# A change to a kernel

A Trainium2 kernel in raw Bass for eight cores. Each change is traced through the code before it is run; then its result is given, and at the end why.

## The inputs

From the reference program:

~~~python
kernel_name = 'mk_seq_postln_d1_jaxref_1024_7f197d'
~~~

The reference program's inputs, by name, type and shape, before any split over the cores:

~~~text
L0_attn_x: float32 [8, 2048, 1024]
L0_attn_W_qkv: float32 [3072, 1024]
L0_attn_b_qkv: float32 [3072]
L0_attn_W_gate: float32 [1024, 1024]
L0_attn_b_gate: float32 [1024]
L0_ffn_wqkv: float32 [2, 1024, 1536]
L0_ffn_q_scale: float32 [2, 64]
L0_ffn_k_scale: float32 [2, 64]
L0_ffn_wo: float32 [2, 512, 1024]
L0_ffn_ln_g: float32 [2, 1024]
L0_ffn_ln_b: float32 [2, 1024]
L0_ffn_w1: float32 [2, 1024, 5460]
L0_ffn_b1: float32 [2, 5460]
L0_ffn_w2: float32 [2, 2730, 1024]
L0_ffn_b2: float32 [2, 1024]
~~~

## The kernel

This version passes the check below. Parts that the changes do not touch are left out, as marked.

~~~python
import numpy as np
import ml_dtypes
from contextlib import ExitStack
import concourse.bass as bass
import concourse.mybir as mybir
from concourse.alu_op_type import AluOpType as OP
from concourse.bass_utils import run_bass_kernel_spmd
F32 = mybir.dt.float32
BF16 = mybir.dt.bfloat16
FP16 = mybir.dt.float16
AX = mybir.AxisListType
AF = mybir.ActivationFunctionType
BB = ml_dtypes.bfloat16
T, D, DJ = 2048, 1024, 8
NB, BT = 4, 512
XW = 16 + BT
HEADS, DH, INNER = 8, 64, 512
WIN = 512
HID = 2730
NPC = 22
TAIL = HID - 21 * 128
QK_SCALE = 8.0
NSTEP = 8
NSLOT = 5
NLOAD = 19
C_K, C_V, C_G, C_Q = 0, 8, 16, 24
C_L, C_LW = 32, 70
O_B1A, O_B1G, O_B2, O_LG, O_LB, O_KS, O_QS = 0, 22, 44, 52, 60, 68, 69
N_VEC = C_L + 2 * C_LW
SEM_NAMES = (
# ... lines 31 to 40 left out
) + tuple(f"wa_in{m}" for m in range(8))
def weave(main, side, lo=0.0, hi=1.0):
    out, n, k = [], len(main), 0
    for i, p in enumerate(main):
        out.append(p)
        f = ((i + 1) / n - lo) / (hi - lo)
        upto = len(side) if i == n - 1 else max(0, min(len(side), int(round(f * len(side)))))
        out += side[k:upto]
        k = max(k, upto)
    return out
def a0_pieces(b, m0=0, m1=DJ):
    return [("a0", b, m, x) for m in range(m0, m1) for x in "GKVQ"]
def ln_stats(kind, i):
    out = [("lq", kind, i, 0)]
    for j in range(DJ):
        if j + 1 < DJ:
            out.append(("lq", kind, i, j + 1))
        out.append(("lst", kind, i, j))
    return out + [("lch", kind, i)]
def qkv_pieces(n):
    out = []
    for c in range(DJ + 2):
        if c >= 2:
            out.append(("zn", n, c - 2))
        if c < DJ:
            out.append(("qk", n, c))
        if 1 <= c <= DJ:
            out.append(("ss", n, c - 1))
        if c % 2 == 1 and c < DJ:
            out.append(("v", n, c // 2))
        if c >= 2:
            out += [("zs", n, c - 2), ("ro", n, c - 2)]
    return out
def attn_pieces(n, fill=()):
    out, k = [], 0
    for u in range(16 + 2):
        if 1 <= u <= 16:
            out.append(("nm", n, u - 1))
        if u < 16:
            out.append(("sc", n, u))
        upto = len(fill) * (2 * u + 1) // 33
        out += fill[k:upto]
        k = max(k, upto)
        if u >= 2:
            out.append(("av", n, u - 2))
            if (u - 2) % 4 == 3:
                out.append(("ot", n, (u - 2) // 4))
        if 1 <= u <= 16:
            out.append(("tp", n, u - 1, 0))
        upto = len(fill) * (2 * u + 2) // 33
        out += fill[k:upto]
        k = max(k, upto)
        if 1 <= u <= 16:
            out.append(("tp", n, u - 1, 1))
    return out
def w1_pieces(n):
    return [("w1", n, c, x) for c in range(NPC - 1) for x in "ga"] + [("w1", n, NPC - 1, "t")]
def w2_pieces(n):
    return [("w2", n, dc, h) for dc in range(DJ) for h in range(4)]
def build_order():
    o = []
    lap = [[("lap", b, jp) for jp in range(4)] for b in range(NB)]
    wo = [[("wo", n, m) for m in range(DJ)] for n in range(NSTEP)]
    hn = [[("hn", n, h) for h in range(2)] for n in range(NSTEP)]
    for b, m in ((0, 0), (1, 0), (0, 1), (1, 1), (0, 2), (0, 3), (1, 2), (0, 4), (0, 5), (1, 3),
                 (0, 6), (0, 7)):
        o += a0_pieces(b, m, m + 1)
    o += weave(a0_pieces(1, 4, 5), ln_stats("A", 0))
    o += weave(a0_pieces(1, 5, 7), lap[0], 0.0, 0.7)
    o += weave(qkv_pieces(0), a0_pieces(1, 7) + a0_pieces(2, 0, 1)) + ln_stats("A", 1)
    o += attn_pieces(0, weave(a0_pieces(2, 1), lap[1], 0.1, 0.6))
    o += ln_stats("A", 2) + wo[0]
    q = qkv_pieces(1)
    o += weave(q, weave(a0_pieces(3, 0, 2), lap[2], 0.0, 0.4)) + ln_stats("F", 0)
    o += attn_pieces(1, weave(a0_pieces(3, 2), hn[0], 0.5, 0.9))
    for n in range(NSTEP):
        l, b = n // NB, n % NB
        side = [("hal", n)]
        if n + 1 < NSTEP:
            side += wo[n + 1]
        if l == 1 and b > 0:
            side += fin_pieces(b - 1)
        if n == 0:
            o += weave(w1_pieces(n), side + ln_stats("A", 3) + lap[3], 0.0, 0.9)
        else:
            o += weave(w1_pieces(n), side, 0.0, 0.5)
        w2 = w2_pieces(n)
        if n + 1 < NSTEP:
            o += w2[:2] + ln_stats("F", n + 1)
            w2 = w2[2:]
        if n + 2 < NSTEP:
            q = qkv_pieces(n + 2)
            q = q[:3] + [hn[n + 1][0]] + q[3:12] + [hn[n + 1][1]] + q[12:]
            o += weave(q, w2[:8])
            o += attn_pieces(n + 2, w2[8:])
        else:
            o += weave(w2, hn[n + 1] if n + 1 < NSTEP else [])
    o += fin_pieces(NB - 1)
    return o
def fin_pieces(b):
    return [("yadd", b, h) for h in range(2)] + ln_stats("Y", b) + [("yap", b, j) for j in range(DJ)]
class Prog:
    def __init__(self, nc):
        self.nc = nc
        self.st = ExitStack()
        self.order = build_order()
        self._number()
        self._declare_dram()
        self._alloc()
        self.S = {n: self.st.enter_context(nc.semaphore(n)) for n in SEM_NAMES}
    def _number(self):
        self.F, self.RB, self.SQ = {}, {}, {}
        self.LQ, self.LAP, self.HC, self.NAP = {}, {}, {}, {}
        self.AI = {}
        filled = sq = lq = ap = halo = 0
        attn = False
        banks = [0, 1, 2]
        for p in self.order:
            k = p[0]
            attn = attn or k == "sc"
            if k == "a0":
                self.AI.setdefault(p[1:3], len(self.AI))
            if k in ("a0", "v", "wo", "w1", "tp") or (k == "w2" and p[3] == 0):
                if k == "tp":
                    r = 2
                elif k == "w1" or (k == "wo" and p[1]) or not attn:
                    r = banks[0]
                else:
                    r = next(x for x in banks if x != 2)
                banks.remove(r)
                banks.append(r)
                self.RB[p[:3] if k == "w2" else p] = r
            if k in ("a0", "lst", "qk", "ss", "zs", "v", "sc", "tp", "av", "wo", "w1") \
                    or (k == "w2" and p[3] == 3):
                filled += 1
                self.F[p] = filled
            if k in ("lq", "qk"):
                self.SQ[p] = sq % 4
                sq += 1
            if k == "lch":
                self.LQ[p[1:]] = lq
                self.LAP[p[1:]] = ap
                lq += 1
            if k in ("lap", "hn", "yap"):
                ap += 1
                self.NAP[p] = ap
            if k == "lap" and p[2] == 3 and p[1] < NB - 1:
                halo += 1
                self.HC["x1", p[1] + 1] = halo
            if k == "hal":
                n, b = p[1], p[1] % NB
                if b < NB - 1:
                    halo += 1
                    self.HC["x2", n + 1] = halo
                if 1 <= n < NB:
                    halo += 1
                    self.HC["x3", n] = halo
        for p in self.order:
            if p[0] in ("lq", "lst"):
                self.LQ[p[1:3]] = self.LQ[p[1], p[2]]
    def _declare_dram(self):
        nc = self.nc
        def inp(name, shape, dt=F32):
            return nc.dram_tensor(name, shape, dt, kind="ExternalInput").ap()
# ... lines 205 to 217 left out
        self.dout = nc.dram_tensor("outT", [D, T], F32, kind="ExternalOutput").ap()
        self.dx1 = nc.dram_tensor("x1h", [NB, 128, DJ * BT], BF16, kind="Internal").ap()
    def sb(self, name, cols, dtype=BF16):
        return self.st.enter_context(self.nc.sbuf_tensor(name, [128, cols], dtype))
    def _alloc(self):
# ... lines 223 to 225 left out
        self.WO = self.sb("WO", 4096)
        self.KT = self.sb("KT", 4 * 2 * BT, FP16)
        self.V = self.sb("V", 8 * BT)
        self.QT = self.sb("QT", 4 * BT, FP16)
        self.OT = self.QT[:].bitcast(BF16)
        self.TAB = self.sb("TAB", 4 * BT, FP16)
        self.SQB = self.sb("SQB", 4 * BT)
        self.RN = self.sb("RN", 2 * BT, F32)
        self.ZN = self.sb("ZN", BT, FP16)
        self.RA = self.sb("RA", BT, FP16)
        self.RBT = self.sb("RBT", BT, FP16)
        self.P = self.sb("P", 2 * 1280)
        self.PT = self.sb("PT", 2 * 1280)
        self.MASK = self.sb("MASK", 256)
        self.NM = self.sb("NM", 4, F32)
        self.DEN = self.sb("DEN", 4, F32)
        self.RC = self.sb("RC", 2, F32)
        self.V1 = self.sb("V1", BT, F32)
        self.R = self.sb("R", BT, F32)
        self.MR = self.sb("MR", BT, F32)
        self.RH = self.sb("RH", BT)
        self.MRH = self.sb("MRH", BT)
        self.TMP = self.sb("TMP", 2 * BT, F32)
        self.SB = self.sb("SB", DJ * BT)
        self.OB = self.SB[:].bitcast(F32)
        self.HN = self.sb("HN", DJ * BT)
        self.GT = self.sb("GT", 2 * BT)
        self.KV = self.sb("KV", BT, F32)[:]
        self.CS = self.sb("CS", BT, F32)[:]
        self.E = self.sb("E", BT, F32)[:]
        self.T1, self.T2 = self.sb("T1", BT)[:], self.sb("T2", BT)[:]
        self.KB, self.GS = self.GT[:, 0:512], self.GT[:, 512:1024]
        self.VEC = self.sb("VEC", N_VEC, F32)
        self.GB = self.sb("GB", 8, F32)
        self.QS = self.sb("QS", 2, F32)
        self.CAR = self.sb("CAR", 8, F32)
        self.CST = self.sb("CST", 4, F32)
        self.ONEM = self.sb("ONEM", 128)
        self.BD = self.sb("BD", 128)
        self.EYE = self.sb("EYE", 128)
        self.SW = self.sb("SW", 128, FP16)
        ps = self.st.enter_context(self.nc.psum_tensor("pR", [128, 3 * 512], F32))
        self.pS = self.st.enter_context(self.nc.psum_tensor("pS", [128, 2048], F32))
        self.pO = self.st.enter_context(self.nc.psum_tensor("pO", [128, 512], F32))
        self.ring = [ps[:, 512 * k:512 * (k + 1)] for k in range(3)]
        self.pT = ps[:, 1024:1536].bitcast(BF16)
        self.XTv = self.XT[:].rearrange("p (j b n) -> p j b n", j=DJ, b=NB)
    def x(self, j, b, shift=0):
        o = (j * NB + b) * XW + 16 - shift
        return self.XT[:, o:o + BT]
    def xs(self, j, b):
        return self.x(j, b, 1 if j >= 4 else 0)
    def xj(self, j0, j1, b, shift=0):
        return self.XTv[:, j0:j1, b, 16 - shift:XW - shift]
    def slot(self, i):
        return self.WA[:, 4096 * (i % NSLOT):4096 * (i % NSLOT + 1)]
    def hg(self, c):
        o = 4096 * NSLOT + 512 * c
        return self.WA[:, o:o + 512]
    def sbank(self, k):
        return self.pS[:, 512 * k:512 * (k + 1)]
    def vec(self, l, o):
        c = C_L + C_LW * l + o
        return self.VEC[:, c:c + 1]
    def kt(self, g, slot, lo, hi):
        o = (g * 2 + slot) * BT
        return self.KT[:, o + lo:o + hi]
    def asum(self, b):
        return self.HN if b == 1 else self.SB
    def lsrc(self, kind, i, j):
        if kind == "A":
            return self.asum(i)[:, BT * j:BT * (j + 1)]
        if kind == "F":
            return self.xs(j, i % NB)
        return self.x(j, i)
    @staticmethod
    def window(n, t):
        return (4 - t if n % NB else 0), t + 1
    def pe(self, e):
        S, F = self.S, self.F
# ... lines 306 to 308 left out
        for p in self.order:
# ... lines 310 to 350 left out
            elif k == "qk":
                _, n, c = p
                l, b = n // NB, n % NB
                if c == 0:
                    if l == 0:
                        e.wait_ge(S["l_ap"], self.NAP["lap", b, 3])
                        e.wait_ge(S["wqkv_in"], 48)
                        e.wait_ge(S["prep"], 6)
                        if b:
                            e.wait_ge(S["halo"], self.HC["x1", b])
                    else:
                        e.wait_ge(S["x3"], 8 * (b + 1))
                        e.wait_ge(S["wqkv_in"], 96)
                        if b:
                            e.wait_ge(S["halo"], self.HC["x3", b])
                    if n_sc:
                        e.wait_ge(S["p_exp"], 2 * n_sc)
# ... lines 368 to 445 left out
            elif k == "tp":
                _, n, u, hd = p
                U = 16 * n + u
# ... lines 449 to 456 left out
            elif k == "av":
                _, n, u = p
                g, t = u // 4, u % 4
                U = 16 * n + u
# ... lines 461 to 481 left out
            elif k == "wo":
# ... lines 483 to 489 left out
                ins.then_inc(S["filled"], 1)
                free[r] = ("x2", 8 * n + m + 1)
            elif k == "w1":
                _, n, c, x = p
                i = NLOAD * n + c // 2
# ... lines 495 to 498 left out
                for j in range(DJ):
                    if c == 0 and x == "g":
                        e.wait_ge(S["hn"], 8 * n + j + 1)
                    ins = e.matmul(bank[0:wd, :],
                                   self.slot(i)[:, w0 + 128 * j:w0 + 128 * j + wd],
# ... lines 504 to 506 left out
                free[r] = ("gelu" if x == "g" else "hg", NPC * n + c + 1)
            elif k == "w2":
                _, n, dc, h = p
                i = NLOAD * n + 11 + dc
# ... lines 511 to 522 left out
                if h == 3:
                    ins.then_inc(S["filled"], 1)
                    free[r] = ("x3", 8 * n + dc + 1)
    def act(self, e):
        S, F = self.S, self.F
# ... lines 528 to 530 left out
        for p in self.order:
# ... lines 532 to 538 left out
                             bias=self.VEC[:, C_K + p[2]:C_K + p[2] + 1]).then_inc(S["k_sb"], 1)
            elif k == "a0" and p[3] == "G":
                i = self.AI[p[1], p[2]]
                e.wait_ge(S["filled"], F[p])
                if i:
                    e.wait_ge(S["gate"], i)
                e.activation(self.E, self.ring[self.RB[p]], AF.Relu,
                             bias=self.GB[:, p[2]:p[2] + 1]).then_inc(S["g_lin"], 1)
                e.wait_ge(S["g_lin"], i + 1)
                e.activation(self.E, self.E, AF.Exp, bias=self.CST[:, 0:1],
                             scale=-1.0).then_inc(S["g_exp"], 1)
                e.wait_ge(S["g_exp"], i + 1)
                e.activation(self.E, self.E, AF.Ln, bias=self.CST[:, 1:2]).then_inc(S["g_ln"], 1)
                e.wait_ge(S["g_ln"], i + 1)
                if i:
                    e.wait_ge(S["gated"], i)
                e.activation(self.GS, self.E, AF.Exp, scale=-1.0).then_inc(S["gate"], 1)
            elif k == "lq":
                _, kind, i, j = p
                q = self.LQ[kind, i]
                if kind == "A":
                    e.wait_ge(S["s_sum"], self.AI[i, j] + 1)
                elif kind == "F":
                    e.wait_ge(S["x2"], 8 * i + j + 1)
                    if j == 4 and i % NB:
                        e.wait_ge(S["halo"], self.HC["x2", i])
                else:
                    e.wait_ge(S["y_add"], 2 * i + j // 4 + 1)
                s = self.SQ[p]
                if sq_user[s]:
                    e.wait_ge(S["filled"], sq_user[s])
                e.activation(self.SQB[:, BT * s:BT * (s + 1)], self.lsrc(kind, i, j),
                             AF.Square).then_inc(S["l_sq"], 1)
                sq_user[s] = F["lst", kind, i, j]
            elif k == "lch":
                _, kind, i = p
                q = self.LQ[kind, i]
                e.wait_ge(S["filled"], F["lst", kind, i, DJ - 1])
                if q:
                    e.wait_ge(S["l_rs"], q)
                e.activation(self.V1[:], self.sbank(2), AF.Square).then_inc(S["l_m2"], 1)
                e.wait_ge(S["l_var"], q + 1)
                e.activation(self.V1[:], self.V1[:], AF.Ln).then_inc(S["l_ln"], 1)
                e.wait_ge(S["l_ln"], q + 1)
                if self.LAP[kind, i]:
                    e.wait_ge(S["l_ap"], self.LAP[kind, i])
                e.activation(self.RH[:] if kind == "F" else self.R[:], self.V1[:], AF.Exp,
                             scale=-0.5).then_inc(S["l_rs"], 1)
            elif k == "qk":
                _, n, c = p
                s = self.SQ[p]
                e.wait_ge(S["filled"], F[p])
                if sq_user[s]:
                    e.wait_ge(S["filled"], sq_user[s])
                e.activation(self.SQB[:, BT * s:BT * (s + 1)], self.sbank(c % 3),
# ... lines 594 to 611 left out
            elif k == "sc":
                _, n, u = p
                U = 16 * n + u
# ... lines 615 to 624 left out
            elif k == "tp" and p[3] == 1:
                _, n, u, _ = p
                U = 16 * n + u
# ... lines 628 to 631 left out
            elif k == "ot":
                _, n, g = p
                e.wait_ge(S["filled"], F["av", n, 4 * g + 3])
                e.copy(self.OT[:, BT * g:BT * (g + 1)], self.pO[:]).then_inc(S["o_sb"], 1)
            elif k == "w1" and p[3] != "a":
                _, n, c, x = p
                m = NPC * n + c
# ... lines 639 to 641 left out
                else:
                    e.wait_ge(S["s_sum"], 32)
                lo, wd = (0, 128) if x == "g" else (64, TAIL)
                g0 = BT * (m % 2)
# ... lines 646 to 648 left out
    def dve(self, e):
        S, F = self.S, self.F
        halo = 0
        e.wait_ge(S["const_in"], 96)
        e.tensor_scalar(self.GB[:], self.VEC[:, C_G:C_G + 8], 80.0, None,
                        op0=OP.add).then_inc(S["prep"], 1)
        for l in range(2):
            e.tensor_scalar_mul(self.QS[:, l:l + 1], self.vec(l, O_QS),
# ... lines 657 to 662 left out
        for p in self.order:
            k = p[0]
            if k == "a0" and p[3] == "V":
# ... lines 666 to 671 left out
                e.scalar_tensor_tensor(self.KV, self.ring[self.RB[p]],
                                       self.VEC[:, C_V + m:C_V + m + 1], self.KB,
                                       op0=OP.add, op1=OP.mult).then_inc(S["kv"], 1)
                e.wait_ge(S["kv"], i + 1)
                if i:
# ... lines 677 to 679 left out
                e.tensor_tensor_scan(self.CS, self.CST[:, 1:2].broadcast_to((128, BT)), self.KV,
                                     self.CAR[:, m:m + 1] if b else 0.0,
                                     op0=OP.mult, op1=OP.add).then_inc(S["cum"], 1)
                e.wait_ge(S["cum"], i + 1)
                e.tensor_copy(self.CAR[:, m:m + 1], self.CS[:, BT - 1:BT]).then_inc(S["carry"], 1)
            elif k == "a0" and p[3] == "Q":
                _, b, m, _ = p
# ... lines 687 to 691 left out
                e.scalar_tensor_tensor(self.T1, self.ring[self.RB[p]],
                                       self.VEC[:, C_Q + m:C_Q + m + 1], self.CS,
                                       op0=OP.add, op1=OP.mult).then_inc(S["t1"], 1)
            elif k == "lch":
                _, kind, i = p
                q = self.LQ[kind, i]
                e.wait_ge(S["l_m2"], q + 1)
                e.scalar_tensor_tensor(self.V1[:], self.sbank(3), 1e-5, self.V1[:],
                                       op0=OP.add, op1=OP.subtract).then_inc(S["l_var"], 1)
                e.wait_ge(S["l_rs"], q + 1)
                if self.LAP[kind, i]:
                    e.wait_ge(S["l_ap"], self.LAP[kind, i])
                if kind == "F":
                    e.tensor_tensor(self.MRH[:], self.sbank(2), self.RH[:],
                                    op=OP.mult).then_inc(S["l_mr"], 1)
                else:
                    e.tensor_tensor(self.MR[:], self.sbank(2), self.R[:],
                                    op=OP.mult).then_inc(S["l_mr"], 1)
            elif k == "lap":
                _, b, jp = p
                a = self.NAP[p]
                tmp = self.TMP[:].rearrange("p (j n) -> p j n", j=2)
                if a > 1:
                    e.wait_ge(S["l_ap"], a - 1)
                e.tensor_tensor(tmp, self.asum(b)[:].rearrange("p (j n) -> p j n", j=DJ)[:, 2 * jp:2 * jp + 2, :],
                                self.R[:].unsqueeze(1).broadcast_to((128, 2, BT)),
                                op=OP.mult).then_inc(S["l_mul"], 1)
                e.wait_ge(S["l_mul"], a)
                e.wait_ge(S["l_mr"], self.LQ["A", b] + 1)
                e.tensor_tensor(self.xj(2 * jp, 2 * jp + 2, b), tmp,
                                self.MR[:].unsqueeze(1).broadcast_to((128, 2, BT)),
                                op=OP.subtract).then_inc(S["l_ap"], 1)
                if jp == 3 and b < NB - 1:
                    e.wait_ge(S["l_ap"], a)
                    e.tensor_copy(self.XTv[:, 4:8, b + 1, 15:16],
                                  self.XTv[:, 4:8, b, XW - 1:XW]).then_inc(S["halo"], 1)
                    halo += 1
            elif k == "hn":
# ... lines 730 to 733 left out
                if n == 0:
                    e.wait_ge(S["l_ap"], self.NAP["lap", 1, 3])
                else:
                    e.wait_ge(S["filled"], F["w1", n - 1, NPC - 1, "t"])
                e.wait_ge(S["x2"], 8 * n + 8)
                if h and b:
                    e.wait_ge(S["halo"], self.HC["x2", n])
                e.tensor_tensor(half, self.xj(4 * h, 4 * h + 4, b, h),
                                self.RH[:].unsqueeze(1).broadcast_to((128, 4, BT)),
                                op=OP.mult).then_inc(S["l_mul"], 1)
                e.wait_ge(S["l_mul"], a)
                e.wait_ge(S["l_mr"], self.LQ["F", n] + 1)
                e.tensor_tensor(half, half, self.MRH[:].unsqueeze(1).broadcast_to((128, 4, BT)),
                                op=OP.subtract).then_inc(S["l_ap"], 1)
                e.wait_ge(S["l_ap"], a)
                for j in range(4 * h, 4 * h + 4):
                    hj = self.HN[:, BT * j:BT * (j + 1)]
                    e.tensor_scalar(hj, hj, self.vec(l, O_LG + j), self.vec(l, O_LB + j),
                                    op0=OP.mult, op1=OP.add).then_inc(S["hn"], 1)
            elif k == "zn":
                _, n, c = p
# ... lines 755 to 759 left out
                e.scalar_tensor_tensor(self.ZN[:], self.sbank(c % 3), scale,
                                       self.RN[:, BT * (c % 2):BT * (c % 2 + 1)],
                                       op0=OP.mult, op1=OP.mult).then_inc(S["zn"], 1)
                e.wait_ge(S["zn"], m + 1)
                if c == 0:
                    e.wait_ge(S["tab_in"], 16 * (n + 1))
                o = BT * (2 if c % 2 == 0 else 0)
                e.tensor_tensor(self.RA[:], self.ZN[:], self.TAB[:, o:o + BT],
                                op=OP.mult).then_inc(S["rot_a"], 1)
            elif k == "ro":
                _, n, c = p
# ... lines 771 to 776 left out
                e.tensor_tensor(self.RBT[:], self.pO[:], self.TAB[:, o:o + BT],
                                op=OP.mult).then_inc(S["rot_b"], 1)
                e.wait_ge(S["rot_a"], m + 1)
                e.wait_ge(S["rot_b"], m + 1)
                dst = self.kt(g, n % 2, 0, BT) if c % 2 == 0 else self.QT[:, BT * g:BT * (g + 1)]
                e.tensor_tensor(dst, self.RA[:], self.RBT[:], op=OP.add).then_inc(S["roped"], 1)
            elif k == "sc":
                _, n, u = p
                U = 16 * n + u
                w = 128 * sum(self.window(n, u % 4))
                for hd in range(2):
# ... lines 788 to 792 left out
                    e.tensor_reduce(self.NM[:, cc:cc + 1], self.pS[:, 1024 * hd:1024 * hd + w],
                                    axis=AX.X, op=OP.min).then_inc(S["s_min"], 1)
            elif k == "nm":
                _, n, u = p
                U = 16 * n + u
# ... lines 798 to 804 left out
                for hd in range(2):
                    o = 1280 * (U % 2) + w * hd
                    e.tensor_scalar(self.P[:, o:o + w], self.P[:, o:o + w], self.RC[:, hd:hd + 1],
                                    None, op0=OP.mult).then_inc(S["p_norm"], 1)
            elif k == "tp" and p[3] == 0:
                _, n, u, _ = p
                U = 16 * n + u
# ... lines 812 to 815 left out
            elif k == "wo":
# ... lines 817 to 819 left out
                if m == 0:
                    if l == 0:
                        e.wait_ge(S["l_ap"], self.NAP["lap", b, 3])
                        e.wait_ge(S[f"x1_st{b}"], 16)
                        if b < NB - 1:
                            e.wait_ge(S["halo"], self.HC["x1", b + 1])
                    else:
                        e.wait_ge(S["x3"], 8 * (b + 1))
                        if b < NB - 1:
                            e.wait_ge(S["halo"], self.HC["x3", b + 1])
                e.tensor_tensor(self.x(m, b), self.ring[self.RB[p]], self.x(m, b),
                                op=OP.add).then_inc(S["x2"], 1)
            elif k == "hal":
                _, n = p
                b = n % NB
                e.wait_ge(S["halo"], halo)
                if b < NB - 1:
                    e.wait_ge(S["filled"], max(F["qk", n + 1, 7], F["v", n + 1, 3]))
                    e.wait_ge(S["x2"], 8 * n + 8)
                    e.tensor_copy(self.XTv[:, 4:8, b + 1, 15:16],
                                  self.XTv[:, 4:8, b, XW - 1:XW]).then_inc(S["halo"], 1)
                    halo += 1
                if 1 <= n < NB:
                    e.wait_ge(S["l_ap"], self.NAP["hn", n, 1])
                    e.wait_ge(S["x3"], 8 * n)
                    e.tensor_copy(self.XTv[:, 4:8, n, 15:16],
                                  self.XTv[:, 4:8, n - 1, XW - 1:XW]).then_inc(S["halo"], 1)
                    halo += 1
            elif k == "w1" and p[3] != "g":
                _, n, c, x = p
                m = NPC * n + c
                wd = 128 if x == "a" else TAIL
                g0 = BT * (m % 2)
                e.wait_ge(S["filled"], F[p])
                e.wait_ge(S["gelu"], m + 1)
                e.scalar_tensor_tensor(self.hg(c)[0:wd, :], self.ring[self.RB[p]][0:wd, :],
                                       self.vec(n // NB, O_B1A + c)[0:wd, :],
                                       self.GT[0:wd, g0:g0 + BT],
                                       op0=OP.add, op1=OP.mult).then_inc(S["hg"], 1)
            elif k == "w2" and p[3] == 3:
                _, n, dc, _ = p
                b = n % NB
                e.wait_ge(S["filled"], F[p])
                if dc == 0:
                    e.wait_ge(S["x2"], 8 * n + 8)
                    if b < NB - 1:
                        e.wait_ge(S["halo"], self.HC["x2", n + 1])
                xt = self.x(dc, b)
                e.scalar_tensor_tensor(xt, self.ring[self.RB[p[:3]]], self.vec(n // NB, O_B2 + dc), xt,
                                       op0=OP.add, op1=OP.add).then_inc(S["x3"], 1)
            elif k == "yadd":
                _, b, h = p
                if h == 0:
                    e.wait_ge(S["x3"], 8 * (NB + b + 1))
                    e.wait_ge(S["x1_ld"], 16 * (b + 1))
                xv = self.xj(4 * h, 4 * h + 4, b)
                e.tensor_tensor(xv, xv, self.SB[:, 2048 * h:2048 * (h + 1)].rearrange(
                    "p (j n) -> p j n", j=4), op=OP.add).then_inc(S["y_add"], 1)
            elif k == "yap":
                _, b, j = p
                a = self.NAP[p]
                u = 2 * b + j // 4
                tmp = self.TMP[:, BT * (j % 2):BT * (j % 2 + 1)]
                e.wait_ge(S["l_ap"], a - 1)
                e.wait_ge(S["y_add"], 2 * b + 2)
                e.tensor_tensor(tmp, self.x(j, b), self.R[:], op=OP.mult).then_inc(S["l_mul"], 1)
                e.wait_ge(S["l_mul"], a)
                e.wait_ge(S["l_mr"], self.LQ["Y", b] + 1)
                if u:
                    e.wait_ge(S[f"out_st{j % 4}"], 16 * u)
                e.tensor_tensor(self.OB[:, BT * (j % 4):BT * (j % 4 + 1)], tmp, self.MR[:],
                                op=OP.subtract).then_inc(S["l_ap"], 1)
    def pool(self, e):
        S, F = self.S, self.F
        def x_load(b):
            e.dma_start(out=self.xj(0, DJ, b),
                        in_=self.dx[b].rearrange("p (j n) -> p j n", j=DJ)).then_inc(S[f"x_in{b}"], 16)
        def wqkv_load(l):
            for c in range(3):
                e.dma_start(out=self.WQKV[:, 4096 * c:4096 * (c + 1)],
                            in_=self.dwqkv[l][:, 4096 * c:4096 * (c + 1)]).then_inc(S["wqkv_in"], 16)
        def slot_load(i):
            n, q = i // NLOAD, i % NLOAD
            l, sem = n // NB, S[f"slot_in{i % NSLOT}"]
            if q < 11:
                w = 4096 if q < 10 else 3072
                e.dma_start(out=self.slot(i)[:, 0:w], in_=self.dw1[l, q][:, 0:w]).then_inc(sem, 16)
            else:
                e.dma_start(out=self.slot(i)[:, 0:128 * NPC],
                            in_=self.dw2[l, q - 11]).then_inc(sem, 16)
        def wa_load(m, lo, hi, sem):
            e.dma_start(out=self.WA[:, 4096 * m + lo:4096 * m + hi],
                        in_=self.dwa[m][:, lo:hi]).then_inc(S[sem], 16)
        wa_load(0, 2048, 3072, "wa_in0")
        for j0, sem in ((0, "x_in0"), (4, "x_in0b")):
            e.dma_start(out=self.xj(j0, j0 + 4, 0),
                        in_=self.dx[0][:, BT * j0:BT * (j0 + 4)].rearrange(
                            "p (j n) -> p j n", j=4)).then_inc(S[sem], 16)
# ... lines 918 to 926 left out
        for p in self.order:
            k = p[0]
            if k == "a0" and p[3] == "Q":
# ... lines 930 to 933 left out
                if i:
                    e.wait_ge(S["s_sum"], i)
                e.tensor_tensor(self.T2, self.T1, self.GS, op=OP.mult).then_inc(S["gated"], 1)
                e.wait_ge(S["gated"], i + 1)
                if b > 1:
                    e.wait_ge(S["l_ap"], self.NAP["lap", 2 * b - 4, m // 2])
                e.tensor_tensor(self.asum(b)[:, BT * m:BT * (m + 1)], self.T2, self.x(m, b),
                                op=OP.add).then_inc(S["s_sum"], 1)
                if b == NB - 1 and m < NSLOT:
                    e.wait_ge(S["filled"], F[p])
                    slot_load(m)
            elif k == "w1" and ((p[2] % 2 == 1 and p[3] == "a") or p[3] == "t"):
                e.wait_ge(S["filled"], F[p])
                i = NLOAD * p[1] + p[2] // 2 + NSLOT
                if i < NLOAD * NSTEP:
                    slot_load(i)
            elif k == "w2" and p[3] == 3:
                if p[1] == 2 and p[2] == 0:
                    e.wait_ge(S["filled"], F["wo", 3, 7])
                    e.dma_start(out=self.WO[:], in_=self.dwo[1]).then_inc(S["wo_in"], 16)
                e.wait_ge(S["filled"], F[p])
                i = NLOAD * p[1] + 11 + p[2] + NSLOT
                if i < NLOAD * NSTEP:
                    slot_load(i)
            elif k == "sc" and p[1] == 3 and p[2] == 0:
                e.wait_ge(S["filled"], max(F["qk", 3, 7], F["v", 3, 3]))
                wqkv_load(1)
    def sp(self, e):
        S = self.S
        def x1_load(b):
            e.dma_start(out=self.SB[:], in_=self.dx1[b]).then_inc(S["x1_ld"], 16)
        e.dma_start(out=self.VEC[:], in_=self.dvec).then_inc(S["const_in"], 16)
        e.dma_start(out=self.ONEM[:], in_=self.dones).then_inc(S["const_in"], 16)
        e.dma_start(out=self.BD[:], in_=self.dbd).then_inc(S["const_in"], 16)
        e.dma_start(out=self.EYE[:], in_=self.deye).then_inc(S["const_in"], 16)
        e.dma_start(out=self.SW[:], in_=self.dsw).then_inc(S["const_in"], 16)
        e.dma_start(out=self.MASK[:], in_=self.dmask).then_inc(S["const_in"], 16)
        e.dma_start(out=self.TAB[:], in_=self.dtab[0]).then_inc(S["tab_in"], 16)
        for p in self.order:
            k = p[0]
            if k == "lap" and p[2] == 3:
                b = p[1]
                e.wait_ge(S["l_ap"], self.NAP[p])
                e.dma_start(out=self.dx1[b].rearrange("p (j n) -> p j n", j=DJ),
                            in_=self.xj(0, DJ, b)).then_inc(S[f"x1_st{b}"], 16)
            elif k == "ro" and p[2] == 7 and p[1] + 1 < NSTEP:
                n = p[1] + 1
                e.wait_ge(S["roped"], 8 * n)
                e.dma_start(out=self.TAB[:], in_=self.dtab[n % NB]).then_inc(S["tab_in"], 16)
            elif k == "w2" and p[1] >= NB and p[2] == 0 and p[3] == 0:
                b = p[1] - NB
                e.wait_ge(S[f"x1_st{b}"], 16)
                if b == 0:
                    e.wait_ge(S["l_ap"], self.NAP["lap", NB - 1, 3])
                else:
                    for s in range(4):
                        e.wait_ge(S[f"out_st{s}"], 32 * b)
                x1_load(b)
            elif k == "yap":
                _, b, j = p
                e.wait_ge(S["l_ap"], self.NAP[p])
                e.dma_start(out=self.dout[128 * j:128 * (j + 1), BT * b:BT * (b + 1)],
                            in_=self.OB[:, BT * (j % 4):BT * (j % 4 + 1)]
                            ).then_inc(S[f"out_st{j % 4}"], 16)
        for s in range(4):
            e.wait_ge(S[f"out_st{s}"], 32 * NB)
        e.nop()
    def build(self):
        with self.nc.Block() as blk:
            blk.sync(self.sp)
            blk.gpsimd(self.pool)
            blk.tensor(self.pe)
            blk.vector(self.dve)
            blk.scalar(self.act)
        self.st.close()
def make_consts():
    c = {}
    q, k = np.arange(128)[:, None], np.arange(128)[None, :]
    bad = np.concatenate([k < q, k > q], axis=1)
    c["mask"] = np.where(bad, 1e30, 0.0).astype(np.float32).astype(BB)
    c["eye"] = np.eye(128, dtype=np.float32).astype(BB)
    c["onem"] = np.full((128, 128), 1.0 / D, np.float32).astype(BB)
    a = np.arange(128)
    c["bd"] = (a[:, None] // 64 == a[None, :] // 64).astype(np.float32).astype(BB)
# ... lines 1018 to 1030 left out
    c["rope"] = np.ascontiguousarray(
        tabs.reshape(128, 4, NB, BT).transpose(2, 0, 1, 3).reshape(NB, 128, 4 * BT)).astype(np.float16)
    return c
def build_and_run(in_maps):
    nc = bass.Bass("TRN2", target_bir_lowering=False, dynamic_dma_scratch_size=8192)
    Prog(nc).build()
    return run_bass_kernel_spmd(nc, in_maps, core_ids=list(range(len(in_maps))))
def make_in_maps(L0_attn_x, L0_attn_W_qkv, L0_attn_b_qkv, L0_attn_W_gate, L0_attn_b_gate,
                 L0_ffn_wqkv, L0_ffn_q_scale, L0_ffn_k_scale, L0_ffn_wo, L0_ffn_ln_g,
# ... lines 1040 to 1051 left out
    wo = np.ascontiguousarray(
        np.asarray(L0_ffn_wo).reshape(2, 4, 128, D).transpose(0, 2, 1, 3).reshape(2, 128, 4096))
    w1 = np.asarray(L0_ffn_w1).reshape(2, DJ, 128, 2 * HID).transpose(0, 2, 1, 3)
    w1h = np.zeros((2, 22, 128, 2, DJ, 128), f)
    for c in range(21):
        w1h[:, c, :, 0] = w1[..., HID + 128 * c:HID + 128 * (c + 1)]
        w1h[:, c, :, 1] = w1[..., 128 * c:128 * (c + 1)]
    w1h[:, 21, :, 0, :, 0:TAIL] = w1[..., 2688:HID]
    w1h[:, 21, :, 0, :, 64:64 + TAIL] = w1[..., HID + 2688:]
    w1h = np.ascontiguousarray(
        w1h.reshape(2, 11, 2, 128, 2048).transpose(0, 1, 3, 2, 4).reshape(2, 11, 128, 4096))
    w2 = np.zeros((2, NPC * 128, D), f)
    w2[:, :HID] = np.asarray(L0_ffn_w2)
    w2h = np.ascontiguousarray(
        w2.reshape(2, NPC, 128, DJ, 128).transpose(0, 3, 2, 1, 4).reshape(2, DJ, 128, NPC * 128))
# ... lines 1067 to 1070 left out
    for l in range(2):
# ... lines 1072 to 1079 left out
        v[:, O_KS] = np.tile(np.asarray(L0_ffn_k_scale)[l], 2)
        v[:, O_QS] = np.tile(np.asarray(L0_ffn_q_scale)[l], 2)
# ... lines 1082 to 1086 left out
def kernel(**inputs):
    in_maps = make_in_maps(**inputs)
    res = build_and_run(in_maps)
    return np.stack([np.asarray(r["outT"]).T for r in res.results])
~~~

## The check

Each version is built for the chip and then run in the instruction-level simulator with its race detector on. The run must end, and the outputs must be finite and agree with the reference within bounds. A version can fail by a data race, a semaphore race, a deadlock, NaN or inf, wrong values, a read of memory that it has not written, or a refusal by the build. The simulator fills memory that was never written with NaN and refuses most reads of bytes that still belong to an earlier tile.

## Change 1, to the kernel above

~~~diff
--- before.py
+++ after.py
@@ -118,12 +118,16 @@
         side = [("hal", n)]
         if n + 1 < NSTEP:
             side += wo[n + 1]
-        if l == 1 and b > 0:
-            side += fin_pieces(b - 1)
+        m = weave(w1_pieces(n), side, 0.0, 0.5)
         if n == 0:
-            o += weave(w1_pieces(n), side + ln_stats("A", 3) + lap[3], 0.0, 0.9)
-        else:
-            o += weave(w1_pieces(n), side, 0.0, 0.5)
+            m = weave(m, ln_stats("A", 3) + lap[3], 0.5, 0.9)
+        elif 1 <= b <= 2 and l == 1:
+            m = weave(m, ln_stats("Y", b - 1) + [("yap", b - 1, j) for j in range(DJ)], 0.0, 0.9)
+        elif n == NSTEP - 1:
+            m = weave(m, [("yap", b - 1, j) for j in range(DJ)], 0.05, 0.7)
+        if l == 1:
+            m = weave(m, [("yadd", b, h) for h in range(2)], 0.5, 0.95)
+        o += m
         w2 = w2_pieces(n)
         if n + 1 < NSTEP:
             o += w2[:2] + ln_stats("F", n + 1)
@@ -134,11 +138,17 @@
             o += weave(q, w2[:8])
             o += attn_pieces(n + 2, w2[8:])
         else:
-            o += weave(w2, hn[n + 1] if n + 1 < NSTEP else [])
-    o += fin_pieces(NB - 1)
+            for p in w2:
+                o.append(p)
+                if n + 1 < NSTEP and p[3] == 1 and p[2] in (1, 2):
+                    o.append(hn[n + 1][p[2] - 1])
+                if p[3] == 3:
+                    o.append(("lq", "Y", b, p[2]))
+                elif p[3] == 2 and p[2]:
+                    o.append(("lst", "Y", b, p[2] - 1))
+            o += [("lst", "Y", b, DJ - 1), ("lch", "Y", b)]
+    o += [("yap", NB - 1, j) for j in range(DJ)]
     return o
-def fin_pieces(b):
-    return [("yadd", b, h) for h in range(2)] + ln_stats("Y", b) + [("yap", b, j) for j in range(DJ)]
 class Prog:
     def __init__(self, nc):
         self.nc = nc
@@ -250,10 +260,10 @@
         self.OB = self.SB[:].bitcast(F32)
         self.HN = self.sb("HN", DJ * BT)
         self.GT = self.sb("GT", 2 * BT)
-        self.KV = self.sb("KV", BT, F32)[:]
-        self.CS = self.sb("CS", BT, F32)[:]
-        self.E = self.sb("E", BT, F32)[:]
-        self.T1, self.T2 = self.sb("T1", BT)[:], self.sb("T2", BT)[:]
+        self.X1 = self.sb("X1", DJ * BT)
+        f = self.X1[:].bitcast(F32)
+        self.KV, self.CS, self.E = f[:, 0:512], f[:, 512:1024], f[:, 1024:1536]
+        self.T1, self.T2 = self.X1[:, 3072:3584], self.X1[:, 3584:4096]
         self.KB, self.GS = self.GT[:, 0:512], self.GT[:, 512:1024]
         self.VEC = self.sb("VEC", N_VEC, F32)
         self.GB = self.sb("GB", 8, F32)
@@ -563,7 +573,7 @@
                     if j == 4 and i % NB:
                         e.wait_ge(S["halo"], self.HC["x2", i])
                 else:
-                    e.wait_ge(S["y_add"], 2 * i + j // 4 + 1)
+                    e.wait_ge(S["x3"], 8 * (NB + i) + j + 1)
                 s = self.SQ[p]
                 if sq_user[s]:
                     e.wait_ge(S["filled"], sq_user[s])
@@ -862,6 +872,8 @@
                 e.wait_ge(S["filled"], F[p])
                 if dc == 0:
                     e.wait_ge(S["x2"], 8 * n + 8)
+                    if n >= NB:
+                        e.wait_ge(S["y_add"], 2 * b + 2)
                     if b < NB - 1:
                         e.wait_ge(S["halo"], self.HC["x2", n + 1])
                 xt = self.x(dc, b)
@@ -870,24 +882,27 @@
             elif k == "yadd":
                 _, b, h = p
                 if h == 0:
-                    e.wait_ge(S["x3"], 8 * (NB + b + 1))
+                    e.wait_ge(S["l_ap"], self.NAP["hn", NB + b, 1])
                     e.wait_ge(S["x1_ld"], 16 * (b + 1))
+                    if b < NB - 1:
+                        e.wait_ge(S["halo"], self.HC["x2", NB + b + 1])
                 xv = self.xj(4 * h, 4 * h + 4, b)
-                e.tensor_tensor(xv, xv, self.SB[:, 2048 * h:2048 * (h + 1)].rearrange(
+                e.tensor_tensor(xv, xv, self.X1[:, 2048 * h:2048 * (h + 1)].rearrange(
                     "p (j n) -> p j n", j=4), op=OP.add).then_inc(S["y_add"], 1)
             elif k == "yap":
                 _, b, j = p
                 a = self.NAP[p]
                 u = 2 * b + j // 4
-                tmp = self.TMP[:, BT * (j % 2):BT * (j % 2 + 1)]
-                e.wait_ge(S["l_ap"], a - 1)
-                e.wait_ge(S["y_add"], 2 * b + 2)
-                e.tensor_tensor(tmp, self.x(j, b), self.R[:], op=OP.mult).then_inc(S["l_mul"], 1)
+                for jj in ((0, 1) if j == 0 else (j + 1,) if j + 1 < DJ else ()):
+                    e.wait_ge(S["l_ap"], a - 1)
+                    e.tensor_tensor(self.TMP[:, BT * (jj % 2):BT * (jj % 2 + 1)], self.x(jj, b),
+                                    self.R[:], op=OP.mult).then_inc(S["l_mul"], 1)
                 e.wait_ge(S["l_mul"], a)
                 e.wait_ge(S["l_mr"], self.LQ["Y", b] + 1)
                 if u:
                     e.wait_ge(S[f"out_st{j % 4}"], 16 * u)
-                e.tensor_tensor(self.OB[:, BT * (j % 4):BT * (j % 4 + 1)], tmp, self.MR[:],
+                e.tensor_tensor(self.OB[:, BT * (j % 4):BT * (j % 4 + 1)],
+                                self.TMP[:, BT * (j % 2):BT * (j % 2 + 1)], self.MR[:],
                                 op=OP.subtract).then_inc(S["l_ap"], 1)
     def pool(self, e):
         S, F = self.S, self.F
@@ -961,7 +976,7 @@
     def sp(self, e):
         S = self.S
         def x1_load(b):
-            e.dma_start(out=self.SB[:], in_=self.dx1[b]).then_inc(S["x1_ld"], 16)
+            e.dma_start(out=self.X1[:], in_=self.dx1[b]).then_inc(S["x1_ld"], 16)
         e.dma_start(out=self.VEC[:], in_=self.dvec).then_inc(S["const_in"], 16)
         e.dma_start(out=self.ONEM[:], in_=self.dones).then_inc(S["const_in"], 16)
         e.dma_start(out=self.BD[:], in_=self.dbd).then_inc(S["const_in"], 16)
@@ -980,14 +995,13 @@
                 n = p[1] + 1
                 e.wait_ge(S["roped"], 8 * n)
                 e.dma_start(out=self.TAB[:], in_=self.dtab[n % NB]).then_inc(S["tab_in"], 16)
-            elif k == "w2" and p[1] >= NB and p[2] == 0 and p[3] == 0:
+            elif k == "w1" and p[1] >= NB and p[2] == 0 and p[3] == "g":
                 b = p[1] - NB
                 e.wait_ge(S[f"x1_st{b}"], 16)
                 if b == 0:
-                    e.wait_ge(S["l_ap"], self.NAP["lap", NB - 1, 3])
+                    e.wait_ge(S["s_sum"], 32)
                 else:
-                    for s in range(4):
-                        e.wait_ge(S[f"out_st{s}"], 32 * b)
+                    e.wait_ge(S["y_add"], 2 * b)
                 x1_load(b)
             elif k == "yap":
                 _, b, j = p
~~~

### Trace

1. The hunks, in diff order.
 - `build_order`, w1 part: `fin_pieces` is gone. For n=0, `A`3 stats and `lap[3]` move to 0.5–0.9. `Y` stats and `yap` get weaves of their own in steps 5 and 6, and `yap` of b=2 in step 7. `yadd` of b is woven into w1 of its own step n=4..7.
 - `build_order`, w2 part: for n=6,7 the `hn`, `lq Y` and `lst Y` pieces are placed between w2 pieces; `yap` of b=3 ends the order.
 - `_alloc`: new `X1`, 4096 bf16 columns, with KV, CS, E, T1, T2 as views.
 - `act` `lq`: `Y` waits on `x3` instead of `y_add`.
 - `dve`: w2 gains a `y_add` wait; `yadd` has new waits and reads X1; `yap` runs its multiply one ahead through TMP.
 - `sp`: `x1_load` fills X1, moves to w1 c=0 "g", and has new waits.

2. Order coverage. `Y`0 stats and `yap` 0 are in w1(5), `Y`1 in w1(6). `Y`2 stats are in w2(6) with `yap` 2 in w1(7), and `Y`3 is in w2(7) with `yap` 3 last. `yadd` 0..3 are in w1(4..7). `hn[7]` comes after pieces (1,1) and (2,1) of w2(6), which survive because only `w2[:2]`, i.e. (0,0) and (0,1), were cut off. Each piece occurs once.

3. n=0: does anything need `lap` 3 earlier? `qkv(2)` follows w1(0) and waits for `lap` of b=2; `qkv(3)` belongs to step 1. `wo[3]` waits on `x1_st3` and sits in step 2. `hal` 0 and `lap[3]` may swap places, but `lap` 3 makes no halo increment (`b < NB - 1`), so the HC numbers stay in the DVE's order. `F`1 still follows `A`3, so groups remain sequential.

4. X1 layout in bytes: KV 0–2048, CS 2048–4096, E 4096–6144, T1 6144–7168, T2 7168–8192. The views are disjoint and have the old dtypes. The five removed tensors took 2+2+2+1+1 KiB, so the total does not grow.

5. Can the first load overwrite live a0 data? SP waits `s_sum` 32 for b=0. There are 32 (b,m) pairs and Pool increments once each, so 32 is the last. That add reads T2 after `gated`; T2 is made from T1 and GS. GS is the last ACT read of E, T1 the last STT read of CS, and the scan read KV before that. The carry copy of the last pair reads CS, but precedes the T1 instruction on VectorE, whose queue the Trainium skill's PSUM page calls strict FIFO; the Q-branch waits in lines 687–691 are left out. SP had also already waited for `lap` 3's `l_ap` in its own stream, a later VectorE result. No open reader shows.

6. Later loads. For b=1 SP waits `y_add` 2, for b=3 `y_add` 6. Each `yadd` pair adds two, so these are the ends of the X1 reads of b-1. `yadd` itself waits `x1_ld` 16*(b+1), so two loads are never in flight on one semaphore; this is the sharing that the skill's DMA page warns about. The DRAM source is guarded by `x1_st{b}`.

7. Does the early in-place `yadd` destroy x2 before its readers finish? The readers of x2 of b are the `F` squares, the `F` `lst` matmuls, `hn`, and the halo copy. `yadd` waits `l_ap` at `NAP["hn", NB + b, 1]`; `hn` follows `l_rs`, which follows the last `lst`, hence the squares. The halo copy to b+1 is covered by `HC["x2", NB + b + 1]`, defined for n=4,5,6; for b=3 there is none. `hal` is first in `side`, before the 0.5 point of the yadd weave. Attention of the next block reads its own block plus column 15, which is a copy. The old value is safe.

8. w2: x becomes x2+x1 after `y_add` 2b+2, then gains w2 and bias with `x3`. For n=7, `y_add` reaches 8 in w1(7), ahead on the same queue. `lq Y` waits `x3` 8*(4+i)+j+1: i=2, j=0 gives 49, and dc=0 of n=6 is increment 49. i=3, j=7 gives 64, the final one. The sum has the same three terms, regrouped, with a bf16 result at each of the same two steps.

9. PE and the interleaved stats at n=6: (0,3), `lq` 0, (1,0)…(1,2), `lst` 0, (1,3), `lq` 1. `lst` 0 needs ACT's square, which needs `x3` 49 from `filled` of (0,3), earlier in every stream. The `lst` banks lie in `pS` (lch reads `sbank(2)` and `sbank(3)`); the open w2 accumulation is in the ring, another bank, so `first_mm` clearing there touches no `lst` bits. The `lst` code on PE lies in lines left out. The group order F7, Y2, Y3 stays sequential, and attention is finished by then.

10. R and MR. `lch` Y2 waits `l_ap` at LAP, which counts `yap` 1 and both `hn[7]` pieces. `yap` 2 uses R in w1(7), and the next writer of R, `lch` Y3, has all of `yap` 2 in its LAP. F7 writes RH and MRH only.

11. `yap` pipeline. Let a be the NAP at j=0; both counters stand at a-1. jj=0 and 1 bring `l_mul` to a and a+1, in halves 0 and 1 of TMP. The subtract waits `l_mul` a and brings `l_ap` to a. Does j=1 overwrite a half in use? jj=2 waits `l_ap` a, so half 0 has been read; then `l_mul` a+1 guards half 1. At j=6, jj=7 brings `l_mul` to a+7; j=7 multiplies nothing and waits `l_mul` a+7. Eight of each, so counts agree again, and no `hn` or `lap` lies inside a `yap` run. R is ready through the `l_rs` wait in DVE's `lch`, which also implies every `x3` of b.

12. OB shares SB. First write in w1(5): `l_ap` a-1 covers `lap` 3, the last reader of the sums in SB, and no x1 load goes there now. Slot reuse waits `out_st` 16*u with u=2b+j//4, the number of earlier stores of that slot: b=0, j=4 gives 16; b=3, j=7 gives 112. The final waits of 128 match eight stores per slot.

13. Deadlock sweep: SP at w1(5) g waits `y_add` 2 from w1(4); at w1(7) it waits 6 from w1(6). SP `yap` stores wait on DVE pieces at the same place in order. `hn[7]` waits `filled` of w1(6) "t" and `x2` 64 from `wo[7]`, both earlier. Every new wait points backward in the order.

14. Weighing: nothing found fails. The riskiest new access is `yadd` writing x in place before w2; `e.wait_ge(S["l_ap"], self.NAP["hn", NB + b, 1])` with the halo wait closes it. Residual doubt lies in the unseen `lst` waits and the last carry read. The forecast is a pass.

Verdict before the run: it passes the check (chance of passing: 87 in 100).

### Result

The version passed the check. It also gave the right result on a Trainium2 chip.

## Why change 1 passed

A near version deadlocked:

~~~text
DeadlockException: Deadlock detected!
simulate(): machine quiescent with 5 timeline(s) still parked — deadlock:
  Core 0: DVE waits for an instruction of its own.
  Core 0: DVE is stuck at I-16813 (EventSemaphore, just before kernel.py:905): l_mr (Sem134) is 10 and must be >= 11. DVE I-16829 (TensorTensor, kernel.py:719) would add 1, but comes 16 instructions after this wait, on the same engine; 5 more instructions would add to it.
[cut]
~~~

From that version to this one:

~~~diff
--- before.py
+++ after.py
@@ -123,6 +123,5 @@
             m = weave(m, ln_stats("A", 3) + lap[3], 0.5, 0.9)
         elif 1 <= b <= 2 and l == 1:
-            m = weave(m, ln_stats("Y", b - 1), 0.0, 0.3)
-            m = weave(m, [("yap", b - 1, j) for j in range(DJ)], 0.35, 0.95)
+            m = weave(m, ln_stats("Y", b - 1) + [("yap", b - 1, j) for j in range(DJ)], 0.0, 0.9)
         elif n == NSTEP - 1:
             m = weave(m, [("yap", b - 1, j) for j in range(DJ)], 0.05, 0.7)
~~~

The easiest thing to break was where the `yap` pieces fall against `lch` of the same block. A `yap` waits with `e.wait_ge(S["l_mr"], self.LQ["Y", b] + 1)`, and VectorE itself makes that increment in `lch`. The rule comes from the code and the message: an engine runs its stream in order, so `lch` must stand first.

`ln_stats("Y", b - 1) + [("yap", b - 1, j) for j in range(DJ)]` is one side list, and `weave` keeps a side list's order for any fractions.

The near version wove twice. At n=5 the main list has 43 + 9 = 52 pieces. The 17 stats pieces end after main piece 16, so `lch` is entry 33 of 69. The second weave applies 0.35 to those 69 entries, and its first `yap` follows entry 27, ahead of `lch`. `LQ["Y", 0]` is 10, so the wait needs 11. The message shows `l_mr` at 10 and the missing TensorTensor 16 instructions later on the same engine.

For b=2, `lch` ends step 6 and `yap` starts in step 7. In-place `yadd` is held by its `l_ap` and `halo` waits.

The trace in hindsight. The forecast was right. Step 13 decided it with "Every new wait points backward in the order", which is true, but the trace never placed `yap` 0 or 1 against its `lch` within w1; step 11 took that order for granted. Steps 7, 8, 11 and 12 close the `yadd`, TMP and OB risks, and their counts recompute.

Step 3: "`hal` 0 and `lap[3]` may swap places". False: `hal` heads `side` and stands before `lap[3]` in both versions.
Step 10: "F7 writes RH and MRH only". False: its `lst` and `lq` work fills SQB and banks 2 and 3, and `lch` writes V1; R and MR stay untouched, as needed.

Steps 5 and 9 leaned on left-out lines (the Q branch, `lst` on PE); the pass settles both for the detector, and the chip result was also right.

To carry over. When a piece list is woven by fractions into a list that already contains its producer, recompute both positions from the lengthened list and check that the producer precedes the waiting piece on their shared engine. Keeping both in one ordered side list removes that dependence on fractions.
